# A change to a kernel

A Trainium2 kernel in raw Bass. Each change is traced through the code before it is run; then its result is given, and at the end why.

## The inputs

From the reference program:

~~~python
kernel_name = 'mk_conv_seq_d2_conv_nchw128_r2_482877'
~~~

The reference program's inputs, by name, type and shape:

~~~text
x: float32 [8, 64, 64, 64]
L0_conv_k_td: float32 [9, 64, 64]
L0_conv_k_dt: float32 [9, 64, 64]
L0_conv_k_lr: float32 [9, 64, 64]
L0_conv_k_rl: float32 [9, 64, 64]
L1_conv_gn1_w: float32 [64]
L1_conv_gn1_b: float32 [64]
L1_conv_w_qkv: float32 [384, 64]
L1_conv_w_out: float32 [64, 128]
L1_conv_gn2_w: float32 [64]
L1_conv_gn2_b: float32 [64]
~~~

## The kernel

This version passes the check below. Parts that the changes do not touch are left out, as marked.

~~~python
import numpy as np
import concourse.bass as bass
from concourse import mybir
from contextlib import ExitStack
F32 = mybir.dt.float32
F16 = mybir.dt.float16
ALU = mybir.AluOpType
ACT = mybir.ActivationFunctionType
B, C, H, W = 8, 64, 64, 64
KW = 9
P = 2 * C
J = W // 2
HALO = 2
TAPS = 2 * HALO + 1
ROW = B * J
# ... lines 16 to 18 left out
SLOTS = 3
# ... lines 20 to 26 left out
RAW_B = RAW_ROWS * W + 2
assert H == W and STEPS % BODY == 0 and LONG_BODY == RAW_ROWS * RAW_SLOTS and STEPS % LONG_BODY == 0
HEADS, DH = 4, 32
assert HEADS * DH == P
NW = W * J
CHUNK = 512
NCHUNK = NW // CHUNK
UNITS = 2 * NCHUNK
KBANKS = NW // 2 // P
# ... lines 36 to 41 stand in the diff
TAP_ORDER = (HALO, 0, 1, 3, 4)
def columns(d):
    off = d - HALO
    return slice(max(0, -off), J - max(0, off)), slice(max(0, off), J + min(0, off))
def constants():
    p = np.arange(P)
    head = p // DH
    group = (p % C) // 2
    row = np.arange(SUBS * DH)
    places = SUBS * head[:, None] + (row // DH)[None, :] == (row % DH)[None, :]
    sub, to = np.divmod(np.arange(SUBS * P), P)
    back = (p % DH)[:, None] == (SUBS * head[to] + sub)[None, :]
    return np.concatenate([np.eye(P), head[:, None] == head[None, :], (group[:, None] == group[None, :]) / 4.0,
                           places, back], axis=1).astype(np.float32)
def build(nc, x, k_td, k_dt, k_lr, k_rl, gn1_w, gn1_b, w_qkv, w_out, gn2_w, gn2_b, consts, out):
    with ExitStack() as ctx:
        def sb(name, shape, dt=F32):
            return ctx.enter_context(nc.sbuf_tensor(name, shape, dt))
        def sem(name):
            return ctx.enter_context(nc.semaphore(name))
# ... lines 62 to 64 left out
        nw, nr = 4 * TAPS * P, SLOTS * B * J
# ... lines 66 to 69 left out
        rows_h = sb("rows_h", [P, H, B, J])
        cols_w = sb("cols_w", [P, W * B * J])
        bank = [ctx.enter_context(nc.psum_tensor(f"bank{n}", [P, 512], F32)) for n in range(8)]
        conv = ((bank[0], bank[4], bank[6]), (bank[1], bank[5], bank[7]))
        key_ps, tok_ps, acc_ps, query_ps, small_ps, out_ps = bank[0:2], bank[2], bank[3], bank[4:6], bank[6], bank[7]
        conv_rows = [[c[:, 0:GB * J].rearrange("p (b j) -> p b j", b=GB) for c in conv[g]] for g in range(GROUPS)]
        rows_of = slice(0, C), slice(C, P)
# ... lines 77 to 80 left out
        qp = flat_h[:, 0:2 * UNITS * CHUNK].rearrange("p (r u n) -> p r u n", r=2, u=UNITS)
        recip_b = flat_h[:, 2 * UNITS * CHUNK:3 * UNITS * CHUNK].rearrange("p (u n) -> p u n", u=UNITS)
        proj = flat_h[:, 3 * UNITS * CHUNK:3 * UNITS * CHUNK + 2 * NW].rearrange("p (r n) -> p r n", r=2)
        yn = sb("yn", [P, 2, NW])
        wts = yn[:, :, :].rearrange("p r n -> p (r n)")[:, 0:4 * TAPS * P].rearrange("p (s t n) -> p s t n", s=4, t=TAPS)
        tok = sb("tok", [P, 2, 512])
        kp = sb("kp", [P, 4, 512])
        ex = sb("ex", [P, 4, 512])
        fin = sb("fin", [P, J, W])
# ... lines 90 to 95 stand in the diff
        ident, same_head, group_mean, head_of = (cst[:, 0:P], cst[:, P:2 * P], cst[:, 2 * P:3 * P],
                                                 cst[:, 3 * P:3 * P + SUBS * DH])
        ones = sb("ones", [P, DH])
        row_of_ones = sb("row_of_ones", [P, 512], F16)
        first_rows = sb("first_rows", [P, P], F16)
        minus_one = sb("minus_one", [P, 1])
        part = sb("part", [P, P])
        half = sb("half", [P, B])
        wl = sb("wl", [P, 3, 2, C])
        wol = sb("wol", [C, P])
# ... lines 106 to 110 left out
        w_o = sb("w_o", [P, C])
# ... lines 112 to 122 left out
        den_w = sb("den_w", [P, SUBS * DH])
        kv = sb("kv", [P, P])
        mix = sb("mix", [P, C])
        mix_last = sb("mix_last", [P, C])
        den = sb("den", [P, SUB])
        recip = sb("recip", [P, 2, SUB])
        stats2 = sb("stats2", [P, NCHUNK, 6])
# ... lines 130 to 157 left out
        yn_ready, tok_done, tok_ready = sem("yn_ready"), sem("tok_done"), sem("tok_ready")
        key_done, key_exp, kp_ready, acc_used = sem("key_done"), sem("key_exp"), sem("kp_ready"), sem("acc_used")
        query_done, query_exp, qp_ready = sem("query_done"), sem("query_exp"), sem("qp_ready")
        acc_read, small_done, small_read = sem("acc_read"), sem("small_done"), sem("small_read")
        recip_ready, normed, norm2 = sem("recip_ready"), sem("normed"), sem("norm2")
        bounced = sem("bounced")
        passed = sem("passed")
        var_ready, scale_ready = sem("var_ready"), sem("scale_ready")
        recip_sent = [sem(f"recip_sent{m}") for m in range(2)]
        normed_last, back_loaded, back_done = sem("normed_last"), sem("back_loaded"), sem("back_done")
        tail_done, tail_read = sem("tail_done"), sem("tail_read")
# ... lines 169 to 174 stand in the diff
        def at_least(eng, s, n):
            if not isinstance(n, int) or n > 0:
                eng.wait_ge(s, n)
        def settled(eng):
            eng.sem_inc(passed, 1)
        def load_weights(eng, s, k):
            for pi, po, tap, pair in ((0, 0, 0, 0), (1, 1, 0, 0), (1, 0, 1, 0), (0, 1, 1, 1)):
                n = TAPS - tap
                eng.dma_start(wts[pi * C:(pi + 1) * C, s, pair:pair + n, po * C:(po + 1) * C],
                              k[tap:KW:2, :, :].rearrange("t i o -> i t o")).then_inc(wts_loaded[s], 16)
        def split_weights(eng, k):
# ... lines 186 to 191 left out
            eng.tensor_scalar(w_low[:, k], wts[:, k], LOW_SCALE, None, ALU.mult).then_inc(w_low_ready[k], 1)
        def small_step(b, n):
            if isinstance(b, int):
                return n + 1 if b == 1 else 6 * b - 8 + (n - 3 if b == B + 1 else n + 1)
            return b * 6 + (n - 7)
        def chunk_of(i):
            return slice(i * CHUNK, (i + 1) * CHUNK)
        def has_next(b, cur):
            return cur and not (isinstance(b, int) and b == B - 1)
        def low_of(eng, b, par):
            at_least(eng, high_part, b + 1)
            for n in (slice(0, NW // 2), slice(NW // 2, NW)):
# ... lines 204 to 214 left out
        def one_head(m, h):
            src = bounce[m, SUBS * h:SUBS * (h + 1), :]
            return bass.AP(tensor=src.tensor, offset=src.offset, ap=[[0, DH], [DH * SUB, UNITS // 2], [1, CHUNK]])
        bounce = nc.dram_tensor("bounce", (2, P, SUB), F32).ap()
        block = ctx.enter_context(nc.Block())
        @block.sync
        def _(sp):
            sp.dma_start(row0[0:C, :, 1:1 + W], x[:, :, 0, :].rearrange("b c w -> c b w")).then_inc(row0_loaded, 16)
            sp.dma_start(row0[C:P, :, 0:W], x[:, :, 0, :].rearrange("b c w -> c b w")).then_inc(row0_loaded, 16)
            def load_raw(n, first, last, loaded):
                s, h0 = n % RAW_SLOTS, 1 + n * RAW_ROWS
                for half in range(2):
                    at = 1 - half
                    sp.dma_start(raw[half * C:(half + 1) * C, s, :, at + first * W:at + last * W],
                                 x[:, :, h0 + first:h0 + last, :].rearrange("b c h w -> c b (h w)")).then_inc(loaded, 16)
# ... lines 230 to 245 left out
            for n, v in enumerate((gn1_w, gn1_b, gn2_w, gn2_b)):
                for d in range(2):
                    sp.dma_start(norm[d * C:(d + 1) * C, n:n + 1], v.rearrange("(c a) -> c a", a=1))\
                      .then_inc(norm_loaded, 16)
            def broadcast(c, m):
                at_least(sp, recip_ready, 2 * c + m + 1)
                settled(sp)
                at_least(sp, recip_sent[m], 64 * c)
                settled(sp)
                sp.dma_start(bounce[m], recip[:, m, :]).then_inc(bounced, 16)
                at_least(sp, bounced, 16 * (2 * c + m + 1))
                settled(sp)
                at_least(sp, normed, UNITS * c)
                for h in range(HEADS):
                    sp.dma_start(recip_b[h * DH:(h + 1) * DH, 4 * m:4 * m + 4, :], one_head(m, h))\
                      .then_inc(recip_sent[m], 16)
            def store(c, rows, fin=fin, sides=(0, 1)):
                for d in sides:
                    dst = out[bass.ds(c, 1), :, :, :] if not isinstance(c, int) else out[c:c + 1]
                    dst = dst.rearrange("o c (j d) w -> d (o c) j w", d=2)[d]
                    sp.dma_start(dst[:, rows, :], fin[d * C:(d + 1) * C, rows, :]).then_inc(stored, 16)
            for c in range(2):
                for m in range(2):
                    broadcast(c, m)
            sp.dma_start(back_to_heads, consts[:, 3 * P + SUBS * DH:].rearrange("p (s n) -> p s n", s=SUBS))\
              .then_inc(back_loaded, 16)
            with sp.Fori(0, (B - 4) // 2) as n:
                for i in range(2):
                    c = n * 2 + (2 + i)
                    for m in range(2):
                        broadcast(c, m)
# ... lines 277 to 284 stand in the diff
            store(B - 3, slice(0, J))
            for h, rows in enumerate(HALVES):
                sp.wait_ge(fin_ready, B + h)
                store(B - 2, rows, fin_tail[:, 0])
            for h, rows in enumerate(HALVES):
                sp.wait_ge(last_ready[h], 1)
                store(B - 1, rows, fin_tail[:, 1], (0,))
            sp.wait_ge(stored, 1 + 32 * (B + 2))
        @block.gpsimd
        def _(pool):
# ... lines 295 to 300 left out
            for d in range(2):
                nc.gpsimd.memset(first_rows[d * C:d * C + 1, :], 1.0).then_inc(cleared, 1)
# ... lines 303 to 308 left out
            def scale_of(images, var, ready):
# ... lines 310 to 312 left out
                nc.gpsimd.tensor_scalar(scale1[:, images], scale1[:, images], norm[:, 0:1], 1.0 / PROJ_SCALE, ALU.mult,
                                        ALU.mult).then_inc(ready, 1)
            scale_of(FIRST, var_ready, scale_ready)
            scale_of(REST, rest_var_ready, rest_scale_ready)
            def normalise_units(b, par, m):
                at_least(pool, recip_sent[m], 64 * b)
                for u in range(4 * m, 4 * m + 4):
                    nc.gpsimd.tensor_tensor(qp[:, 1 - par, u, :], qp[:, 1 - par, u, :], recip_b[:, u, :],
                                            ALU.mult).then_inc(normed, 1)
            def scale_of_output(b, par):
# ... lines 323 to 326 left out
                nc.gpsimd.tensor_scalar(scale2[:, par:par + 1], scale2[:, par:par + 1], norm[:, 2:3], None,
                                        ALU.mult).then_inc(scale_ready, 1)
            def scale_and_shift(b, par):
# ... lines 330 to 332 left out
                nc.gpsimd.tensor_scalar(shift2[:, par:par + 1], dev2[:, 3:4], scale2[:, par:par + 1],
                                        norm[:, 3:4], ALU.mult, ALU.add).then_inc(affine_ready, 1)
            def finish(b, par):
                at_least(pool, affine_done, b - 1)
                at_least(pool, stored, b * 32 - 63)
                nc.gpsimd.tensor_tensor(
                    fin[:, :, :].rearrange("p j w -> p w j"),
                    proj[:, par, :].rearrange("p (w j) -> p w j", j=J),
                    cols[:, :, bass.ds(b - 2, 1), :].rearrange("p w o j -> p w (o j)"), ALU.add)\
                    .then_inc(fin_ready, 1)
            def iteration(b, par, cur, prev, pp):
                if has_finished(b):
                    finish(b - 1, 1 - par)
                if prev:
                    normalise_units(b, par, 0)
# ... lines 348 to 354 stand in the diff
            def residual(q):
                pool.wait_ge(affine_done, B - 1 + q // 2)
                rows = slice(q * J // 4, (q + 1) * J // 4)
                last = nc.gpsimd.tensor_tensor(
                    fin_tail[:, 0, rows, :].rearrange("p j w -> p w j"),
# ... lines 360 to 365 stand in the diff
            pool.wait_ge(tail_read, 8)
            scale_of_output(B + 1, 1)
            for q in (1, 2, 3):
                residual(q)
        @block.tensor
        def _(pe):
            for k in range(4):
                rows = (1, 64, 128, 191)[k]
                pe.wait_ge(w_high_ready[k], 1)
                with pe.Fori(0, STEPS - BODY + 1, BODY) as s:
                    for u in range(BODY):
                        for g in range(GROUPS):
                            pe.wait_ge(high_ready[g], s + (rows + u))
                            for part_n, (rows_16, ready, w) in enumerate(
# ... lines 380 to 384 left out
                                for d in TAP_ORDER:
                                    to, of = columns(d)
                                    last = nc.tensor.matmul(conv_rows[g][u % SLOTS][:, :, to], w[:, k, d, :],
# ... lines 388 to 390 left out
                            last.then_inc(conv_done[g], 1)
# ... lines 392 to 394 left out
            for n in range(3):
                nc.tensor.transpose(tok_ps[:, n * P:(n + 1) * P], wl[:, n].rearrange("p d c -> p (d c)"), ident)
            nc.tensor.transpose(acc_ps[:, 0:C], wol[:, :], cst[0:C, 0:C]).then_inc(wt_done, 1)
            def image_mean(n, images, to, ready, done):
                pe.wait_ge(ready, n + 1)
                nc.tensor.matmul(to[:, n * B + images.start:n * B + images.stop], group_mean,
                                 (agg[:, images, 0], spread[:, images])[n], start=True, stop=True).then_inc(done, 1)
            for n in range(2):
                image_mean(n, FIRST, small_ps, stat_ready, stat_done)
            def token_major(b, par, i):
# ... lines 405 to 407 left out
                if first and i < NCHUNK - 1:
# ... lines 409 to 413 left out
                at_least(pe, tok_ready, 4 * b + i)
                for n in range(4):
                    at = (4 * i + n) * P
                    for k in range(2):
                        t = nc.tensor.matmul(tok_ps[:, n * P:(n + 1) * P], split[:, par, k, at:at + P],
                                             ident_16[:, :], start=n == k == 0, stop=k == 1, skip_group_check=True)
                t.then_inc(tok_done, 1)
            def keys(b, par, i):
                at_least(pe, kp_ready, KBANKS * b + 2 * i)
                for d in range(2):
                    nc.tensor.matmul(key_ps[d][:, :], first_rows[rows_of[d], :], row_of_ones[rows_of[d], :],
                                     start=True, stop=False)
                for n in range(4):
                    at = (4 * i + n) * P
                    for k, w in ((0, w_two_high), (0, w_two_low), (1, w_two_high)):
                        for d in range(2):
                            last = nc.tensor.matmul(key_ps[d][:, n * P:(n + 1) * P], split[rows_of[d], par, k, at:at + P],
                                                    w[rows_of[d], 1], start=False, stop=n == 3 and k == 1)
                            if n == 3 and k == 1:
                                last.then_inc(key_done, 1)
            def queries(b, par, i):
                at_least(pe, qp_ready, UNITS * b + 2 * i)
                for d in range(2):
                    nc.tensor.matmul(query_ps[d][:, :], first_rows[rows_of[d], :], row_of_ones[rows_of[d], :],
                                     start=True, stop=False)
                for k, w in ((0, w_two_high), (0, w_two_low), (1, w_two_high)):
                    for d in range(2):
                        last = nc.tensor.matmul(query_ps[d][:, :], w[rows_of[d], 0],
                                                split[rows_of[d], par, k, i * CHUNK:(i + 1) * CHUNK],
                                                start=False, stop=k == 1)
                        if k == 1:
                            last.then_inc(query_done, 1)
            def gather(b, i):
                at_least(pe, kp_ready, KBANKS * b + 2 * i + 2)
                at_least(pe, tok_ready, 4 * b + i + 1)
                if i == 0:
                    at_least(pe, acc_read, b)
                for n in range(4):
                    for d in range(2):
                        nc.tensor.matmul(acc_ps[d * C:(d + 1) * C, 0:P], tok[:, i % 2, n * P + d * C:n * P + (d + 1) * C],
                                         kp[:, (2 * i + d) % 4, n * P:(n + 1) * P],
                                         start=i == 0 and n == 0, stop=i == 3 and n == 3, skip_group_check=True)
                for n in range(4):
                    last = nc.tensor.matmul(acc_ps[DH * n:DH * (n + 1), P:3 * P], ones[:, :],
                                            kp[:, (2 * i + n // 2) % 4, (n % 2) * 2 * P:(n % 2 + 1) * 2 * P],
                                            start=False, stop=i == 3, skip_group_check=True)
                last.then_inc(acc_used, 1)
            def sums(to):
                for d in range(2):
                    nc.tensor.matmul(to[:, 0:P], acc_s[:, d * P:(d + 1) * P], part[:, :],
                                     start=d == 0, stop=d == 1)
                return nc.tensor.matmul(to[:, P:2 * P], w_v[:, :], acc_g[:, :], start=True, stop=True)
            def group_sums(v):
                return nc.tensor.matmul(small_ps[:, 0:1], group_mean, v, start=True, stop=True)
            def small(b, n):
                at_least(pe, small_read, small_step(b, n) - 1)
                if n == 0:
                    at_least(pe, acc_read, b)
                    last = sums(small_ps)
                if n == 2:
                    last = nc.tensor.matmul(small_ps[:, 0:C], kv[:, :], w_o[:, :], start=True, stop=True)
                if n >= 4:
                    at_least(pe, stat_ready, 2 * (b - 2) + n - 1)
                    last = group_sums(agg2[:, 0:1] if n == 4 else dev2[:, 2:3])
                last.then_inc(small_done, 1)
            def denominators(b, par, m):
                at_least(pe, small_read, small_step(b, 2 * m + 1) - 1)
                at_least(pe, qp_ready, UNITS * (b - 1) + 4 * m + 4)
                for s in range(SUBS):
                    for u in range(4):
                        last = nc.tensor.matmul(small_ps[DH * u:DH * (u + 1), 0:SUB], den_w[:, s * DH:(s + 1) * DH],
                                                qp[:, 1 - par, 4 * m + u, s * SUB:(s + 1) * SUB],
                                                start=s == 0, stop=s == SUBS - 1)
                last.then_inc(small_done, 1)
            def output(c, cpar, i):
                at_least(pe, proj_read, NCHUNK * c + i)
                at_least(pe, normed, UNITS * c + 2 * i + 2)
                for d in range(2):
                    last = nc.tensor.matmul(out_ps[d * C:(d + 1) * C, :], mix[:, :],
                                            qp[:, cpar, 2 * i + d, :], start=True, stop=True)
                last.then_inc(proj_done, 1)
            def iteration(b, par, cur, prev, pp):
                for i in range(4):
                    if cur:
                        token_major(b, par, i)
                        keys(b, par, i)
                    if i == 0 and prev and not pp:
                        image_mean(0, REST, out_ps, rest_stat_ready, rest_stat_done)
                    if i < 2 and prev:
                        small(b, 2 * i)
                    if cur and i == 3:
# ... lines 505 to 507 left out
                    if cur:
# ... lines 509 to 511 left out
                    if cur and i in (1, 2):
                        gather(b, i - 1)
                    if i == 0 and prev and not pp:
                        image_mean(1, REST, out_ps, rest_stat_ready, rest_stat_done)
                    if i < 2 and prev:
                        denominators(b, par, i)
                    if i == 0 and pp:
                        output(b - 2, par, 3)
                    if i == 3 and prev:
                        at_least(pe, small_read, small_step(b, 2))
                        if not pp:
                            pe.wait_ge(rest_shift_ready, 1)
                        output(b - 1, 1 - par, 0)
                    if i == 3 and pp:
# ... lines 526 to 532 stand in the diff
                for s in range(SUBS):
                    for u in range(4):
                        last = nc.tensor.matmul(last_den_ps[m][DH * u:DH * (u + 1), 0:SUB],
                                                den_w[:, s * DH:(s + 1) * DH],
# ... lines 537 to 593 stand in the diff
            pe.wait_ge(stat_ready, 2 * B + 2)
            pe.wait_ge(tail_read, 7)
            group_sums(dev2[:, 2:3]).then_inc(tail_done, 1)
        @block.vector
        def _(dve):
            def row_low_part(slot, g, rows):
                gb = slice(g * GB, (g + 1) * GB)
                dve.wait_ge(row_ready[g], rows)
                nc.vector.tensor_tensor(low[:, slot, gb, :], state[:, slot, gb, :],
                                        high[:, slot, gb, :], ALU.subtract).then_inc(low_ready[g], 1)
            def start(g, rows, src):
                gb = slice(g * GB, (g + 1) * GB)
# ... lines 606 to 608 left out
            def step(u, g, rows, add, beside):
                slot = (u + 1) % SLOTS
                gb = slice(g * GB, (g + 1) * GB)
                for to, ready in ((high[:, slot, gb, :], high_ready), (state[:, slot, gb, :], row_ready)):
                    nc.vector.scalar_tensor_tensor(
                        out=to, in0=conv[g][u % SLOTS][:, 0:GB * J].rearrange("p (b j) -> p b j", b=GB), scalar=0.0, in1=add,
# ... lines 615 to 617 left out
            nc.vector.memset(wts[C:P, :, TAPS - 1, 0:C], 0.0)
            nc.vector.memset(wts[0:C, :, 0, C:P], 0.0).then_inc(blanked, 1)
# ... lines 620 to 623 left out
            for k in range(4):
# ... lines 625 to 632 left out
                def steps(n, stat=None):
                    s = n * body
                    down = n * -body + (H - 2)
                    for u in range(body):
# ... lines 637 to 641 left out
                        for g in range(GROUPS):
                            gb = slice(g * GB, (g + 1) * GB)
# ... lines 644 to 672 left out
            def spread_of(images, ps, at):
                link(nc.vector.scalar_tensor_tensor(out=dev[:, images], in0=ps[:, images], scalar=-1.0,
                                                    in1=agg[:, images, 0], op0=ALU.mult, op1=ALU.add), at)
                link(nc.vector.tensor_tensor(dev[:, images], dev[:, images], dev[:, images], ALU.mult), at + 1)
# ... lines 677 to 679 left out
            def shift_of(images, ps, at):
                link(nc.vector.scalar_tensor_tensor(out=shift1[:, images], in0=ps[:, images], scalar=-1.0,
                                                    in1=scale1[:, images], op0=ALU.mult, op1=ALU.mult), at)
# ... lines 683 to 693 left out
            spread_of(FIRST, small_ps, 2).then_inc(stat_ready, 1)
# ... lines 695 to 698 left out
            variance_of(FIRST, small_ps).then_inc(var_ready, 1)
# ... lines 700 to 702 left out
            shift_of(FIRST, small_ps, 4).then_inc(shift_ready, 1)
            dve.wait_ge(shift_ready, 1)
            def normalise(b, par):
                at_least(dve, query_done, UNITS * (b - 1))
                one = lambda v: v[:, bass.ds(b, 1)]
                nc.vector.tensor_scalar(yn[:, par, :].rearrange("p (w j) -> p w j", j=J),
                                        cols[:, :, bass.ds(b, 1), :].rearrange("p w o j -> p w (o j)"),
                                        one(scale1), one(shift1), ALU.mult, ALU.add).then_inc(yn_ready, 1)
            def keys(b, i):
                for m in (2 * i, 2 * i + 1):
                    at_least(dve, key_exp, KBANKS * b + m + 1)
                    at_least(dve, acc_used, 4 * b + m // 2 - 1)
                    nc.vector.scalar_tensor_tensor(out=kp[:, m % 4, :], in0=ex[:, m % 2, :], scalar=1.0,
                                                   in1=key_ps[m % 2][:, :], op0=ALU.min, op1=ALU.max)\
                        .then_inc(kp_ready, 1)
            def queries(b, par, i):
                for u in (2 * i, 2 * i + 1):
                    at_least(dve, query_exp, UNITS * b + u + 1)
                    at_least(dve, proj_done, NCHUNK * (b - 2) + i + 1)
                    nc.vector.scalar_tensor_tensor(out=qp[:, par, u, :], in0=ex[:, 2 + u % 2, :], scalar=1.0,
                                                   in1=query_ps[u % 2][:, :], op0=ALU.min, op1=ALU.max)\
                        .then_inc(qp_ready, 1)
            def small(b, n):
                at_least(dve, small_done, small_step(b, n))
                if n == 0:
                    nc.vector.tensor_tensor(den_w[:, :], small_ps[:, 0:P], head_of, ALU.mult)
                    nc.vector.tensor_tensor(kv[:, :], small_ps[:, P:2 * P], same_head, ALU.mult).then_inc(small_read, 1)
                if n == 2:
                    nc.vector.tensor_copy(mix[:, :], small_ps[:, 0:C]).then_inc(small_read, 1)
                if n == 4:
                    at_least(dve, affine_ready, b - 1)
                    mean2 = small_ps[:, 0:1]
                    nc.vector.tensor_scalar(dev2[:, 3:4], mean2, -1.0, None, ALU.mult)
                    nc.vector.scalar_tensor_tensor(out=dev2[:, 0:1], in0=mean2, scalar=-1.0, in1=agg2[:, 0:1],
                                                   op0=ALU.mult, op1=ALU.add).then_inc(small_read, 1)
                    at_least(dve, small_read, small_step(b, n))
                    nc.vector.tensor_scalar(dev2[:, 2:3], dev2[:, 0:1], dev2[:, 0:1], agg2[:, 1:2],
                                            ALU.mult, ALU.add).then_inc(stat_ready, 1)
                if n == 5:
                    nc.vector.tensor_scalar(dev2[:, 1:2], small_ps[:, 0:1], EPS_GN, None, ALU.add)\
                        .then_inc(small_read, 1)
                if n in (1, 3):
                    m = n // 2
                    at_least(dve, recip_ready, 2 * (b - 1) + m)
                    nc.vector.tensor_scalar(den[:, :], small_ps[:, 0:SUB], EPS_ATTN, None, ALU.add).then_inc(small_read, 1)
                    at_least(dve, small_read, small_step(b, n))
                    at_least(dve, bounced, 16 * (2 * (b - 2) + m + 1))
                    nc.vector.reciprocal(recip[:, m, :], den[:, :]).then_inc(recip_ready, 1)
# ... lines 751 to 754 left out
            def output_stats(b, par, m):
                at_least(dve, proj_read, NCHUNK * (b - 2) + 2 * m + 2)
                for i in (2 * m, 2 * m + 1):
                    last = nc.vector.bn_stats(stats2[:, i, :], proj[:, par, i * CHUNK:(i + 1) * CHUNK])
                if m == 1:
                    last.then_inc(norm2, 1)
                    aggregate_output(norm2, b - 1)
            def rest_of_stats(i):
                if i == 1:
                    for b in range(5, B):
                        last = last_stats(b)
                    link(last, 5)
                if i > 1:
                    for b in ((2, 3, 4), (5, 6, 7))[i - 2]:
                        last = aggregate(b)
                    if i == 3:
                        last.then_inc(rest_stat_ready, 1)
            def iteration(b, par, cur, prev, pp):
                for i in range(4):
                    if cur:
# ... lines 775 to 777 left out
                    if i == 0 and prev and not pp:
                        dve.wait_ge(rest_stat_ready, 1)
                        dve.wait_ge(rest_stat_done, 1)
                        spread_of(REST, out_ps, 6).then_inc(rest_stat_ready, 1)
                    if i < 2 and prev:
                        small(b, 2 * i)
                    if cur:
# ... lines 785 to 787 left out
                    if i == 0 and prev and not pp:
                        dve.wait_ge(rest_stat_done, 2)
                        variance_of(REST, out_ps).then_inc(rest_var_ready, 1)
                    if i < 2 and prev:
# ... lines 792 to 794 left out
                    if cur and not prev:
                        rest_of_stats(i)
                    if i == 1 and prev and not pp:
                        dve.wait_ge(rest_scale_ready, 2)
                        shift_of(REST, out_ps, 8).then_inc(rest_shift_ready, 1)
                        dve.wait_ge(rest_shift_ready, 1)
                    if i == (1 if prev and not pp else 0) and has_next(b, cur):
                        normalise(b + 1, 1 - par)
                    if i == 3 and has_next(b, cur):
                        low_of(dve, b + 1, 1 - par)
            def deviation(step):
                dve.wait_ge(tail_done, step)
                nc.vector.tensor_scalar(dev2[:, 3:4], small_ps[:, 0:1], -1.0, None, ALU.mult)
                nc.vector.scalar_tensor_tensor(out=dev2[:, 0:1], in0=small_ps[:, 0:1], scalar=-1.0, in1=agg2[:, 0:1],
                                               op0=ALU.mult, op1=ALU.add).then_inc(tail_read, 1)
                dve.wait_ge(tail_read, step)
                nc.vector.tensor_scalar(dev2[:, 2:3], dev2[:, 0:1], dev2[:, 0:1], agg2[:, 1:2],
                                        ALU.mult, ALU.add).then_inc(stat_ready, 1)
# ... lines 813 to 818 stand in the diff
            def last_reciprocal(m):
                dve.wait_ge(tail_done, 2 + m)
                sum_ = (den, acc_g)[m]
# ... lines 822 to 858 stand in the diff
                deviation(7)
                variance(8)
                first, second = HALVES
                mine = lambda rows: proj[:, 1, :].rearrange("p (w j) -> p w j", j=J)[:, :, rows]
                dve.wait_ge(last_read, NCHUNK)
                dve.wait_ge(scale_ready, 2 * (B + 1))
                nc.vector.tensor_scalar(shift2[:, 1:2], dev2[:, 3:4], scale2[:, 1:2], norm[:, 3:4], ALU.mult, ALU.add)\
                    .then_inc(affine_ready, 1)
                nc.vector.scalar_tensor_tensor(out=fin_tail[:, 1, first, :].rearrange("p j w -> p w j"), in0=mine(first),
                                               scalar=scale2[:, 1:2], in1=cols[:, :, B - 1, first], op0=ALU.mult,
# ... lines 869 to 872 left out
            for i in range(NCHUNK):
                w = slice(i * CHUNK // J, (i + 1) * CHUNK // J)
                nc.vector.tensor_scalar(yn[:, 0, i * CHUNK:(i + 1) * CHUNK].rearrange("p (w j) -> p w j", j=J),
                                        cols[:, w, 0, :], scale1[:, 0:1], shift1[:, 0:1], ALU.mult, ALU.add)\
                    .then_inc(yn_ready, 1)
                n = chunk_of(i)
                dve.wait_ge(yn_ready, i + 1)
                if i == NCHUNK - 1:
# ... lines 881 to 883 left out
                nc.vector.tensor_tensor(split[:, 0, 1, n], yn[:, 0, n], split[:, 0, 0, n],
                                        ALU.subtract).then_inc(low_part if i == NCHUNK - 1 else first_low, 1)
# ... lines 886 to 888 left out
        def _(act):
            load_weights(act, 0, k_td)
            def down(slot, n, between=lambda: None):
                for g in range(GROUPS):
                    gb = slice(g * GB, (g + 1) * GB)
                    act.wait_ge(high_ready[g], n)
                    act.activation(high_down[:, slot, gb, :], high[:, slot, gb, :], ACT.Copy,
# ... lines 896 to 900 left out
            def save(slot, to):
                act.activation(to, state[:, slot, :, :], ACT.Copy).then_inc(saved, 1)
            def scatter(pw, u, n=0):
                ph, jh = u % 2, n * -3 + (H // 2 - 1 - (u + 1) // 2)
                dst = cols_w[ph * C:(ph + 1) * C, :].rearrange("p (w two b j) -> p w two b j", two=2, b=B, j=J)
                dst = dst[:, :, pw, :, bass.ds(jh, 1)].rearrange("p w b o -> p (o b) w")
                s = act.activation(dst, state[pw * C:(pw + 1) * C, (u + 1) % SLOTS, :, :], ACT.Copy)
# ... lines 908 to 932 left out
            act.activation(w_two[:, :, :].rearrange("p q n -> p (q n)"), tok_ps[:, 0:2 * P], ACT.Copy, scale=PROJ_SCALE)
            act.activation(w_two_high[:, :, :].rearrange("p q n -> p (q n)"), tok_ps[:, 0:2 * P], ACT.Copy,
                           scale=PROJ_SCALE)
            act.activation(w_v[:, :], tok_ps[:, 2 * P:3 * P], ACT.Copy, scale=PROJ_SCALE)
            act.activation(ident_16[:, :], ident, ACT.Copy)
            act.activation(w_o[:, :], acc_ps[:, 0:C], ACT.Copy).then_inc(wt_ready, 1)
            def high_of_cols(b, par, n, ready):
                w = slice(n.start // J, n.stop // J)
                act.activation(split[:, par, 0, n].rearrange("p (w j) -> p w j", j=J), cols[:, w, b, :], ACT.Identity,
                               bias=shift1[:, b:b + 1], scale=scale1[:, b:b + 1]).then_inc(ready, 1)
            def high_of(b, par):
                at_least(act, yn_ready, b + NCHUNK)
                act.activation(split[:, par, 0], yn[:, par], ACT.Copy).then_inc(high_part, 1)
            def tokens(b, i):
                at_least(act, tok_done, 4 * b + i + 1)
                at_least(act, acc_used, 4 * b + i - 1)
                act.activation(tok[:, i % 2, :], tok_ps[:, :], ACT.Copy).then_inc(tok_ready, 1)
            def gathered(b):
                at_least(act, acc_used, 4 * b)
                at_least(act, small_read, small_step(b, 0) - 1)
                act.activation(acc_g[:, :], acc_ps[:, 0:P], ACT.Copy)
                act.activation(acc_s[:, :], acc_ps[:, P:3 * P], ACT.Copy).then_inc(acc_read, 1)
            def collect(c, cpar, chunks):
                for i in chunks:
                    at_least(act, proj_done, NCHUNK * c + i + 1)
                    if i == 0:
                        at_least(act, fin_ready, c)
                    act.activation(proj[:, cpar, i * CHUNK:(i + 1) * CHUNK], out_ps[:, :], ACT.Copy)\
                       .then_inc(proj_read, 1)
            def iteration(b, par, cur, prev, pp):
                for i in range(4):
                    if i == 0 and prev:
                        gathered(b)
                    if cur:
                        tokens(b, i)
                        for m in (2 * i, 2 * i + 1):
                            at_least(act, key_done, KBANKS * b + m + 1)
                            at_least(act, kp_ready, KBANKS * b + m - 1)
                            act.activation(ex[:, m % 2, :], key_ps[m % 2][:, :], ACT.Exp, bias=minus_one[:, :])\
                               .then_inc(key_exp, 1)
                    if cur:
                        for u in (2 * i, 2 * i + 1):
                            at_least(act, query_done, UNITS * b + u + 1)
                            at_least(act, qp_ready, UNITS * b + u - 1)
                            act.activation(ex[:, 2 + u % 2, :], query_ps[u % 2][:, :], ACT.Exp, bias=minus_one[:, :])\
                               .then_inc(query_exp, 1)
                    if i == 0 and pp:
                        collect(b - 2, par, (2, 3))
                    if i == 0 and has_finished(b):
                        affine(b - 1, 1 - par, slice(0, J))
                    if i == 2 and has_next(b, cur):
                        high_of(b + 1, 1 - par)
                if prev:
                    collect(b - 1, 1 - par, (0,) if isinstance(b, int) and b == B - 1 else (0, 1))
            def affine(b, par, rows):
                at_least(act, affine_ready, b)
                part_o = proj[:, par, :].rearrange("p (w j) -> p w j", j=J)[:, :, rows]
                act.activation(part_o, part_o, ACT.Identity, bias=shift2[:, par:par + 1],
# ... lines 991 to 1006 stand in the diff
                act.wait_ge(affine_ready, B + 1)
                act.wait_ge(last_read, NCHUNK)
                part_o = proj[:, 1, :].rearrange("p (w j) -> p w j", j=J)[:, :, second]
                act.activation(part_o, part_o, ACT.Identity, bias=shift2[:, 1:2], scale=scale2[:, 1:2])\
                   .then_inc(last_affine, 1)
                act.wait_ge(last_sum, 1)
                act.activation(fin_tail[:, 1, first, :], fin_tail[:, 1, first, :], ACT.Identity, bias=shift2[:, 1:2],
                               scale=1.0).then_inc(last_ready[0], 1)
                for h, rows in enumerate(HALVES):
                    act.wait_ge(last_ready[h], 1)
                    dst = out[B - 1:B].rearrange("o c (j d) w -> d (o c) j w", d=2)[1]
                    act.dma_start(dst[:, rows, :], fin_tail[C:P, 1, rows, :]).then_inc(stored, 16)
            act.wait_ge(shift_ready, 1)
            for i in range(NCHUNK):
                high_of_cols(0, 0, chunk_of(i), high_part if i == NCHUNK - 1 else first_high)
# ... lines 1022 to 1025 left out
def kernel(**inputs):
# ... lines 1027 to 1033 left out
    args.append(nc.dram_tensor("out", (B, C, H, W), F32, kind="ExternalOutput").ap())
# ... lines 1035 to 1037 left out
~~~

## The check

Each version is built for the chip and then run in the instruction-level simulator with its race detector on. The run must end, and the outputs must be finite and agree with the reference within bounds. A version can fail by a data race, a semaphore race, a deadlock, NaN or inf, wrong values, a read of memory that it has not written, or a refusal by the build. The simulator fills memory that was never written with NaN and refuses most reads of bytes that still belong to an earlier tile. The race detector takes semaphore waits and drains, with what follows from them, as order. Queue order serves between TensorE's matmuls and transposes, except in the row-tile case below; on another engine it does not order a compute instruction's write after an earlier compute instruction's read, whatever the distance. It also counts as data races, when nothing orders them, two engines on one PSUM bank and 32-partition quadrant, reads included; two matmuls from different row tiles of one tiling mode into one bank and quadrant; and two Pool instructions in which different Q7 cores both read or both write the same 16 partitions, the cores being counted from each operand's start partition. A wait on an engine's compute instruction covers its earlier compute instructions. Most reads of SBUF or PSUM bytes last written under another tensor's name are refused, padding included.

## Change 1, to the kernel above

~~~diff
--- before.py
+++ after.py
@@ -36,6 +36,7 @@
 EPS_GN, EPS_ATTN = 1e-5, 1e-6
 SUBS = 4
 SUB = CHUNK // SUBS
+LAST_ORDER = (0, 1, 3, 2)
 HALVES = slice(0, J // 2), slice(J // 2, J)
 BLOCKS = STEPS // BODY
 FIRST, REST = slice(0, 2), slice(2, B)
@@ -90,6 +91,7 @@
         fin_tail = recip_b.rearrange("p u n -> p (u n)").rearrange("p (c j w) -> p c j w", c=2, j=J)
         back_to_heads = scan_rows[:, 0:SUBS * P].rearrange("p (s n) -> p s n", s=SUBS)
         back_ps = (key_ps[0], key_ps[1], query_ps[0], query_ps[1], acc_ps, key_ps[0], key_ps[1], query_ps[0])
+        back_before_ps = (key_ps[0], key_ps[1], tok_ps, query_ps[0])
         last_den_ps = (small_ps, acc_ps)
         last_ps = (out_ps, tok_ps, query_ps[1], acc_ps)
         cst = sb("cst", [P, 3 * P + SUBS * DH])
@@ -169,6 +171,7 @@
         last_stated = sem("last_stated")
         last_out, last_read, last_sum, last_affine = (sem("last_out"), sem("last_read"), sem("last_sum"),
                                                       sem("last_affine"))
+        normed_before, back_copied, normed_late = sem("normed_before"), sem("back_copied"), sem("normed_late")
         last_ready = [sem(f"last_ready{h}") for h in range(2)]
         proj_done, proj_read = sem("proj_done"), sem("proj_read")
         affine_ready, affine_done, fin_ready = sem("affine_ready"), sem("affine_done"), sem("fin_ready")
@@ -277,8 +280,7 @@
                     at_least(sp, fin_ready, n * 2 + (i + 2))
                     settled(sp)
                     store(n * 2 + i, slice(0, J))
-            for m in range(2):
-                broadcast(B - 2, m)
+            broadcast(B - 2, 0)
             sp.wait_ge(fin_ready, B - 2)
             store(B - 4, slice(0, J))
             sp.wait_ge(fin_ready, B - 1)
@@ -348,7 +350,7 @@
                 if pp:
                     at_least(pool, small_read, small_step(b, 5))
                     scale_and_shift(b, par)
-                if prev:
+                if prev and has_next(b, cur):
                     normalise_units(b, par, 1)
             batches(pool, iteration)
             finish(B - 1, 1)
@@ -360,6 +362,10 @@
                     proj[:, 0, :].rearrange("p (w j) -> p w j", j=J)[:, :, rows], cols[:, :, B - 2, rows], ALU.add)
                 if q % 2:
                     last.then_inc(fin_ready, 1)
+            for u in (6, 7):
+                pool.wait_ge(back_copied, u - 5)
+                nc.gpsimd.tensor_tensor(qp[:, 1, u, :], qp[:, 1, u, :], recip_b[:, u, :], ALU.mult)\
+                    .then_inc(normed_late, 1)
             pool.wait_ge(tail_read, 6)
             scale_and_shift(B, 0)
             residual(0)
@@ -526,7 +532,7 @@
                         small(b, 5)
                     if cur and i == 3:
                         gather(b, 3)
-                    if i == 3 and prev:
+                    if i == 3 and prev and has_next(b, cur):
                         output(b - 1, 1 - par, 1)
             batches(pe, iteration)
             def last_denominators(m):
@@ -537,57 +543,65 @@
                                                 qp[:, 1, 4 * m + u, s * SUB:(s + 1) * SUB],
                                                 start=s == 0, stop=s == SUBS - 1)
                 last.then_inc(tail_done, 1)
-            def reciprocals_back(m):
-                pe.wait_ge(recip_ready, 2 * (B - 1) + m + 1)
+            def reciprocals_back(c, m, to):
+                pe.wait_ge(recip_ready, 2 * c + m + 1)
                 for s in range(SUBS):
                     for u in range(4):
                         here = slice(DH * u, DH * (u + 1))
-                        last = nc.tensor.matmul(back_ps[4 * m + u][:, s * SUB:(s + 1) * SUB], back_to_heads[here, s, :],
+                        last = nc.tensor.matmul(to[u][:, s * SUB:(s + 1) * SUB], back_to_heads[here, s, :],
                                                 recip[here, m, :], start=True, stop=True)
                 last.then_inc(back_done, 1)
             def one_before_last(i):
-                pe.wait_ge(normed, UNITS * (B - 2) + 2 * i + 2)
                 for d in range(2):
-                    last = nc.tensor.matmul((out_ps, tok_ps)[i - 2][d * C:(d + 1) * C, :], mix[:, :], qp[:, 0, 2 * i + d, :],
-                                            start=True, stop=True)
+                    last = nc.tensor.matmul((small_ps, out_ps, tok_ps)[i - 1][d * C:(d + 1) * C, :], mix[:, :],
+                                            qp[:, 0, 2 * i + d, :], start=True, stop=True)
                 last.then_inc(proj_done, 1)
             def last_output(i):
-                pe.wait_ge(normed_last, 2 * i + 2)
                 for d in range(2):
                     last = nc.tensor.matmul(last_ps[i][d * C:(d + 1) * C, :], mix_last[:, :], qp[:, 1, 2 * i + d, :],
                                             start=True, stop=True)
                 last.then_inc(last_out, 1)
+            pe.wait_ge(back_loaded, 16)
+            pe.wait_ge(kp_ready, KBANKS * B)
+            pe.wait_ge(tok_ready, 4 * B)
+            pe.wait_ge(qp_ready, UNITS * B - 1)
+            reciprocals_back(B - 2, 1, back_before_ps)
             pe.wait_ge(acc_read, B)
-            pe.wait_ge(kp_ready, KBANKS * B)
-            sums(key_ps[0]).then_inc(tail_done, 1)
+            pe.wait_ge(qp_ready, UNITS * B)
+            sums(query_ps[1]).then_inc(tail_done, 1)
+            pe.wait_ge(small_read, small_step(B - 1, 5))
+            pe.wait_ge(normed, UNITS * (B - 2) + 4)
+            one_before_last(1)
             pe.wait_ge(tail_read, 1)
-            pe.wait_ge(qp_ready, UNITS * B)
-            pe.wait_ge(small_read, small_step(B - 1, 5))
             pe.wait_ge(proj_read, NCHUNK * (B - 2) + 2)
-            for m in range(2):
-                last_denominators(m)
+            last_denominators(0)
+            pe.wait_ge(normed_before, 2)
+            one_before_last(2)
+            last_denominators(1)
             pe.wait_ge(tail_read, 2)
             nc.tensor.matmul(small_ps[:, 0:C], kv[:, :], w_o[:, :], start=True, stop=True).then_inc(tail_done, 1)
-            pe.wait_ge(back_loaded, 16)
-            reciprocals_back(0)
-            one_before_last(2)
-            pe.wait_ge(tok_ready, 4 * B)
+            pe.wait_ge(normed_before, 4)
             one_before_last(3)
+            reciprocals_back(B - 1, 0, back_ps[0:4])
             pe.wait_ge(normed_last, 3)
             pe.wait_ge(tail_read, 3)
-            reciprocals_back(1)
+            reciprocals_back(B - 1, 1, back_ps[4:8])
             pe.wait_ge(tail_read, 4)
             pe.wait_ge(proj_read, NCHUNK * (B - 2) + 3)
             last_output(0)
             pe.wait_ge(stat_ready, 2 * B - 1)
             group_sums(agg2[:, 0:1]).then_inc(tail_done, 1)
             pe.wait_ge(proj_read, NCHUNK * (B - 1))
+            pe.wait_ge(normed_last, 4)
             last_output(1)
-            last_output(2)
+            pe.wait_ge(normed_last, 5)
+            pe.wait_ge(normed_late, 2)
+            last_output(3)
             pe.wait_ge(stat_ready, 2 * B)
             pe.wait_ge(tail_read, 5)
             group_sums(dev2[:, 2:3]).then_inc(tail_done, 1)
-            last_output(3)
+            pe.wait_ge(normed_last, 6)
+            last_output(2)
             pe.wait_ge(stat_ready, 2 * B + 1)
             pe.wait_ge(tail_read, 6)
             group_sums(agg2[:, 0:1]).then_inc(tail_done, 1)
@@ -813,6 +827,10 @@
             def variance(step):
                 dve.wait_ge(tail_done, step)
                 nc.vector.tensor_scalar(dev2[:, 1:2], small_ps[:, 0:1], EPS_GN, None, ALU.add).then_inc(tail_read, 1)
+            def normalised_before_last(u):
+                dve.wait_ge(back_done, 1)
+                nc.vector.tensor_tensor(qp[:, 0, u, :], qp[:, 0, u, :], back_before_ps[u - 4][:, :], ALU.mult)\
+                    .then_inc(normed_before, 1)
             def stats_before_last(i):
                 dve.wait_ge(proj_read, NCHUNK * (B - 2) + i + 1)
                 return nc.vector.bn_stats(stats2[:, i, :], proj[:, 0, chunk_of(i)])
@@ -822,37 +840,40 @@
                 nc.vector.tensor_scalar(sum_[:, :], last_den_ps[m][:, 0:SUB], EPS_ATTN, None, ALU.add)\
                     .then_inc(tail_read, 1)
                 dve.wait_ge(tail_read, 2 + m)
-                dve.wait_ge(bounced, 16 * (2 * (B - 2) + m + 1))
+                if m == 0:
+                    dve.wait_ge(bounced, 16 * (2 * (B - 2) + 1))
                 nc.vector.reciprocal(recip[:, m, :], sum_[:, :]).then_inc(recip_ready, 1)
             def last_normalised(u):
-                dve.wait_ge(back_done, u // 4 + 1)
+                dve.wait_ge(back_done, u // 4 + 2)
                 nc.vector.tensor_tensor(qp[:, 1, u, :], qp[:, 1, u, :], back_ps[u][:, :], ALU.mult).then_inc(normed_last, 1)
             def tail():
+                stats_before_last(0)
+                for u in (4, 5):
+                    normalised_before_last(u)
                 dve.wait_ge(tail_done, 1)
-                nc.vector.tensor_tensor(den_w[:, :], key_ps[0][:, 0:P], head_of, ALU.mult)
-                nc.vector.tensor_tensor(kv[:, :], key_ps[0][:, P:2 * P], same_head, ALU.mult).then_inc(tail_read, 1)
-                stats_before_last(0)
+                nc.vector.tensor_tensor(den_w[:, :], query_ps[1][:, 0:P], head_of, ALU.mult)
+                nc.vector.tensor_tensor(kv[:, :], query_ps[1][:, P:2 * P], same_head, ALU.mult).then_inc(tail_read, 1)
+                for u in (6, 7):
+                    normalised_before_last(u)
+                last_reciprocal(0)
                 stats_before_last(1)
-                for m in range(2):
-                    last_reciprocal(m)
+                last_reciprocal(1)
                 dve.wait_ge(tail_done, 4)
                 nc.vector.tensor_copy(mix_last[:, :], small_ps[:, 0:C]).then_inc(tail_read, 1)
                 for u in (0, 1):
                     last_normalised(u)
                 stats_before_last(2)
-                for u in (2, 3):
-                    last_normalised(u)
+                last_normalised(2)
                 stats_before_last(3).then_inc(norm2, 1)
                 aggregate_output(norm2, B - 1)
-                for u in (4, 5):
+                for u in (3, 4):
                     last_normalised(u)
                 dve.wait_ge(affine_ready, B - 1)
                 deviation(5)
-                for u in (6, 7):
-                    last_normalised(u)
+                last_normalised(5)
                 variance(6)
-                for i in range(NCHUNK):
-                    dve.wait_ge(last_out, i + 1)
+                for n, i in enumerate(LAST_ORDER):
+                    dve.wait_ge(last_out, n + 1)
                     nc.vector.bn_stats(stats2[:, i, :], last_ps[i][:, :]).then_inc(last_stated, 1)
                 aggregate_output(last_stated, NCHUNK)
                 dve.wait_ge(affine_ready, B)
@@ -991,16 +1012,20 @@
                                scale=scale2[:, par:par + 1]).then_inc(affine_done, 1)
             def tail():
                 gathered(B)
-                collect(B - 2, 0, (1,))
-                affine(B - 1, 1, slice(0, J))
-                for i in (2, 3):
+                for i in (1, 2, 3):
                     act.wait_ge(proj_done, NCHUNK * (B - 2) + i + 1)
-                    act.activation(proj[:, 0, chunk_of(i)], (out_ps, tok_ps)[i - 2][:, :], ACT.Copy).then_inc(proj_read, 1)
+                    act.activation(proj[:, 0, chunk_of(i)], (small_ps, out_ps, tok_ps)[i - 1][:, :], ACT.Copy)\
+                       .then_inc(proj_read, 1)
+                    if i == 1:
+                        affine(B - 1, 1, slice(0, J))
+                act.wait_ge(back_done, 3)
+                for u in (6, 7):
+                    act.activation(recip_b[:, u, :], back_ps[u][:, :], ACT.Copy).then_inc(back_copied, 1)
                 act.wait_ge(fin_ready, B - 1)
-                for i in range(NCHUNK):
-                    act.wait_ge(last_stated, i + 1)
+                for n, i in enumerate(LAST_ORDER):
+                    act.wait_ge(last_stated, n + 1)
                     act.activation(proj[:, 1, chunk_of(i)], last_ps[i][:, :], ACT.Copy).then_inc(last_read, 1)
-                    if i == 1:
+                    if n == 1:
                         for rows in HALVES:
                             affine(B, 0, rows)
                 first, second = HALVES
~~~

### Trace

1. The diff, hunk by hunk.
- `LAST_ORDER = (0, 1, 3, 2)` sets the order of the last image's chunks.
- `back_before_ps = (bank0, bank1, bank2, bank4)`.
- Semaphores `normed_before`, `back_copied`, `normed_late` are added.
- SP: only `broadcast(B - 2, 0)` remains for c = 6.
- Pool: `normalise_units(b, par, 1)` is skipped at b = 7. Units 6 and 7 of `qp[:, 1]` are multiplied by `recip_b` after `back_copied`.
- PE: `output(6, 0, 1)` leaves the loop, and the tail is reordered over banks 0 to 7.
- DVE: `normalised_before_last(4..7)`, new `sums` bank (bank5), reordered tail.
- ACT: chunks 1 to 3 of image 6 come from banks 6, 7, 2. Banks of units 6 and 7 are copied to `recip_b`. The last chunks follow `LAST_ORDER`.

2. Which iterations lose the second half? `has_next(b, cur)` is false for the integer b = 7 (B - 1), and also when `cur` is false. With `prev` true, b = 7 handles image 6 (`1 - par` = 0). So `normalise_units(7, 1, 1)` goes, which is image 6 units 4 to 7. If `batches` ran an iteration 8 with cur false, its m = 0 half would also have needed a `normed` count for image 7, which `normed_last` serves instead. `batches` is left out; the tails (`gathered(B)`, `finish(B - 1, 1)`) show that the loop ends at 7.

3. `normed` counts. Image c gives 8. After image 5: 48. Image 6 m = 0 gives 52 = `UNITS * (B - 2) + 4`. `output(6, 0, 0)` in iteration 7 waits for 50. `one_before_last(1)` waits for 52 and reads units 2 and 3. These close. SP's `broadcast(6, 0)` waits `normed` ≥ 48.

4. `bounced` and `recip_sent`. `bounced` after c = 6, m = 0 is 16 × 13 = 208. `last_reciprocal(0)` waits 16 × (12 + 1) = 208 before it rewrites `recip[:, 0]`. For m = 1 the old reader was SP; the new reader is PE in `reciprocals_back(6, 1)`. DVE waits `tail_done` ≥ 3 in `last_reciprocal(1)`, incremented after that matmul on the in-order PE, so the overwrite is ordered. In iteration 7, `small(7, 3)` waits `bounced` ≥ 16 × (2·5 + 2) = 192, c = 5's value. `recip_ready` reaches 14 after image 6; `reciprocals_back(6, 1)` waits 2·6 + 2 = 14. `last_reciprocal` makes 15 and 16; the waits 2·7 + 1 and 2·7 + 2 match. Does another count of `bounced` or `recip_sent[1]` expect the missing DMA? The SP end waits `stored` only, and no printed tail line waits on `recip_sent[1]`.

5. `back_loaded`. The load into `scan_rows` is issued on SP before the Fori and PE waits 16. PE waits for this earlier than before, and nothing in the load depends on the tail.

6. The first reciprocals: banks 0, 1, 2, 4. Banks 0 and 1 were last read by ACT Exp and DVE key min/max; `kp_ready` ≥ 64 (KBANKS = NW/2/P = 2048/256 = 8, times 8) covers DVE, and each DVE item waits `key_exp`, hence ACT. Bank 2 was last read by `tokens(7, 3)`, which is `tok_ready` 32. Bank 4 is `query_ps[0]`, used by even units; unit 6 gives `qp_ready` = 63 = `UNITS * B - 1`. Unit 6 was read by ACT first, then DVE, both covered. Bank 5 is not touched. The matmul is K = 32 at row tile 32u, M = 128. Each u has its own bank, and all four s of one bank use the same row tile, so two row tiles never share a bank.

 But earlier matmuls in these banks come from full-K or 64-row tiles, and `keys` uses `rows_of[d]` per bank. Their completion is known through the reader waits, so no overlap is left. `out_ps`, `small_ps` and `acc_ps` are not in this set.

7. Values: `recip[here, m, :]` has row 4h + sub in one group u. `back_to_heads` gives the spread for unit 4m + u. The units of `back_before_ps[u - 4]` are 4..7, with u index 0..3, m = 1. This matches `last_normalised`'s use for image 7. `back_done` counts: 1 after this, 2 after image 7 m = 0, 3 after m = 1. `last_normalised(u)` waits u // 4 + 2: 2, then 3. ACT's wait 3 matches.

8. DVE `normalised_before_last` has SBUF `qp` and one PSUM input, legal. Does `qp[:, 0, 4..7]` still have another reader? The denominators of image 6 m = 1 read them in `denominators(7, ., 1)`; `recip_ready` = 14 follows from `small_done` of that. DVE itself waited on that `small_done` in `small(7, 3)`. The write of `qp[:, 0, u]` was by DVE in iteration 6, and its completion is observed through PE's `qp_ready` ≥ 8·6 + 8 wait in `denominators(7, ., 1)`. Ordered.

9. The `sums` in bank 5. PE waits `acc_read` ≥ 8 and `qp_ready` ≥ 64. Unit 7's Exp was waited on by DVE. So bank 5 is free. `sums(to)` uses `part`, `acc_s`, `acc_g`, `w_v`, all K = 128. `tail_done` = 1. DVE reads `query_ps[1][:, 0:256]` after it. `den_w` is overwritten while a reader exists? Its last reader is `denominators(7, ., 1)`, whose `small_done` DVE waited on. `kv`'s last reader, `small(7, 2)`, is likewise covered. `tail_read` = 1.

10. `one_before_last(1)` writes bank 6, `small_ps`. The wait `small_read` ≥ `small_step(7, 5)` covers DVE's reads there: that is the last small step. It reads `mix[:, :]`, written by DVE at `small(7, 2)`; `small_read` at 5 is later, covered. `proj_done`: before it, `output(6, 0, 0)` gives 4·6 + 1 = 25; now 26. ACT waits 24 + 1 + 1 = 26 for i = 1. Then ACT copies `small_ps` into `proj[:, 0, chunk 1]`, `proj_read` to 26.
 `last_denominators(0)` writes `small_ps` after `proj_read` ≥ 24 + 2 = 26. Is `proj_read` 25 produced? The iteration-7 `collect(6, 0, (0,))` gives it. So closed. M = 64 outputs at d·64 use column tiles with full K; no row-tile conflict.

11. Does PE's `proj_read` ≥ 26 wait cycle? ACT needs `gathered(B)`, which waits `acc_used` ≥ 32 and `small_read` ≥ `small_step(8, 0) - 1`. For b == B the value is 6·8 − 8 + 1 = 41, minus 1 is 40, which is `small_step(7, 5)` = 42 − 8 + 6 = 40. Then `proj_done` 26. PE before it waits only DVE loop values and `normed` 52, which needs Pool's `normalise_units(7, 1, 0)`. No cycle. In DVE's tail, `stats_before_last(0)` waits `proj_read` 25, from ACT's iteration 7. Fine.

12. `one_before_last(2)` writes bank 7 (`out_ps`) once `normed_before` ≥ 2 (units 4, 5). Bank 7's previous reader is ACT's `collect(6, 0, (0,))`, `proj_read` 25, covered by PE's wait 26. `proj_done` = 27. DVE units 4, 5 are before `tail_done` 1 in DVE's queue and need only `back_done` 1. Good.
 `last_denominators(1)` writes bank 3, `acc_ps`, at 0:128. Bank 3 was read by `gathered(B)`; `acc_read` ≥ 8 covers. `tail_done`: 1 sums, 2 den(0), 3 den(1), 4 mix. `last_reciprocal(m)` waits 2 + m.

13. The deadlock around `small_ps` again: PE waits `tail_read` ≥ 2. DVE: `tail_read` 1, units 6, 7, `last_reciprocal(0)` reads bank 6 → `tail_read` 2, then waits `bounced` 208, which was met already by SP (`normed` 52 implies it). Then PE writes `mix_last` product in bank 6 and `tail_done` 4. `stats_before_last(1)` waits `proj_read` 26. Then `last_reciprocal(1)`: `tail_done` 3, reads bank 3 into `acc_g`. `acc_g` was read by the PE `sums`; complete by `tail_done` ≥ 1. ACT wrote `acc_g`, and PE's `acc_read` orders it. `tail_read` 3; copy → 4. `tail_done` 4 needs only `tail_read` 2.

14. `one_before_last(3)` writes bank 2 after `normed_before` ≥ 4. DVE unit 6 read `back_before_ps[2]` = bank 2, complete by count 3. The waits on `normed_before` count DVE in-order increments. `proj_done` = 28.
 `reciprocals_back(7, 0, banks 0, 1, 4, 5)`: banks 0, 1 last read by units 4, 5, bank 4 by unit 7; `normed_before` 4 covers. Bank 5 was read by DVE for `den_w`/`kv`, `tail_read` ≥ 1, covered. Row tiles: `sums` in bank 5 is K = 128 and was read already. `recip_ready` ≥ 15. `back_done` 2.

15. `reciprocals_back(7, 1, (acc_ps, bank0, bank1, bank4))` after `normed_last` ≥ 3 (units 0, 1, 2 read banks 0, 1, 4) and `tail_read` ≥ 3 (bank 3 read). Does DVE reach `last_normalised(2)`? It precedes with `stats_before_last(2)`, `proj_read` 27, ACT's copy of bank 7. ACT's copy follows `affine(B - 1, 1, ...)`, which waits `affine_ready` ≥ 7. That comes from Pool `scale_and_shift` of iteration 7, before Pool's `finish` and the new wait on `back_copied`. So it proceeds. The old order put `affine` after chunk 1 too.
 The unit assignments: u = 4 → bank 3, 5 → bank 0, 6 → bank 1, 7 → bank 4.

16. ACT copies after `back_done` 3: banks 1 and 4 into `recip_b[:, 6..7]`. `recip_b` overlays `fin_tail`: `recip_b` u n is 8·512 = 4096; `fin_tail` c = 2, J·W = 2048 each. Units 6, 7 occupy 3072 to 4095, the second half of `fin_tail[:, 1]`. Who else touches those bytes? `fin_tail[:, 1, second]` is rows 16 to 31, offset 2048 + 1024 = 3072. So exactly `second`. Writers there: the last image's second half, on Pool or DVE, after `last_affine`; the `last_sum` lines lie partly unseen.
 The previous contents of `recip_b[:, 6..7]`: DMA of `broadcast(5, 1)`, waited by Pool in `normalise_units(6, 0, 1)` (`recip_sent[1]` ≥ 384) and read by Pool. Is the ACT write ordered after that read? `normed` 48 → SP `broadcast(6, 0)` waits → `normed` 52 → PE → `proj_done` → ACT. Transitive, also `recip_sent[0]` to Pool. Closed.

17. Pool's multiply: `pool.wait_ge(back_copied, u - 5)`: 1 and 2. It reads `recip_b` and `qp[:, 1, 6..7]`, all SBUF. Was `qp[:, 1, 6/7]` written by DVE (iteration 7) and read by PE `last_denominators(1)`? `back_done` 3 follows PE's denominators and `recip_ready` 16, and PE waited `qp_ready` 64. Transitively ordered through ACT. `normed_late` 2 lets `last_output(3)` read units 6, 7.
 `residual(0)` writes `fin_tail[:, 0, 0:8]`, elements 0 to 511, unit 0: image 6's `recip_b` unit 0, read by Pool itself at `normalise_units(7, 1, 0)`. A Pool write after a Pool read needs order. It waits `affine_done` ≥ 7, given by ACT's `affine(7, 1)` (image 5). The wait for 7 lies beyond the first-half affine of image 6, issued after `last_stated` 2. That chain includes `normed` 52, so it covers Pool's earlier read.

18. The last outputs. `last_output(0)` → bank 7 after `proj_read` 27; `last_output(1)` → bank 2 after 28, units 2, 3 by `normed_last` 4. `last_output(3)` → bank 3, whose reader was unit 4 (`normed_last` 5). `last_output(2)` → bank 5, reader unit 3 (count 4), operands by count 6. The PE order 0, 1, 3, 2 equals `LAST_ORDER`, so each `last_out` count names the right bank.

19. Cycle test over that stretch. DVE: unit 2, stats 3 (`proj_read` 28), aggregate, units 3, 4, `deviation(5)`, unit 5, `variance(6)`. PE: `stat_ready` 15, `tail_done` 5, `normed_last` 4 and 5 (before `deviation(5)` on DVE), `normed_late` 2, `stat_ready` 16, `tail_done` 6, `normed_last` 6 (before `variance(6)`). ACT copies before waiting `fin_ready` 7; Pool does `finish` before waiting `back_copied`. No cycle.

20. Same-engine write after read on DVE: `stats_before_last(0)` now runs ahead of `tail_done` 1 and writes `stats2[:, 0]`, which image 5's aggregate read. Is that read finished? The aggregate lines and the later call sites of `small` on DVE are left out. `small(7, 5)` on DVE must wait `small_done` 40, and PE's matmul for it waits `stat_ready`, incremented behind the aggregate. That orders it. `den` is rewritten after `tail_done` 2, which follows PE's wait for `recip_ready` 14, so the earlier reciprocal's read is over.

21. PSUM neighbours: ACT reads banks 1 and 4 while DVE may read banks 3, 5, 0 and 6 and PE may write 7, 6 and 2. All are distinct at each time. DVE and ACT reads of `last_ps` are ordered by `last_stated`.

22. Forecast: no count, bank or alias fails in the printed lines. The riskiest new access is ACT's copy into `recip_b[:, 6:8]`, over `fin_tail` bytes; `act.wait_ge(back_done, 3)` and the `normed` chain close it. The next is `small_ps` carrying chunk 1, closed by `pe.wait_ge(proj_read, NCHUNK * (B - 2) + 2)`. A pass is expected, with some doubt from the omitted lines.

Verdict before the run: it passes the check (chance of passing: 82 in 100).

### Result

The version passed the check.

## Why change 1 passed

A near version failed with a data race:

~~~text
RaceCondition: Single-core race (core 0)
READ(rows_h) without proper synchronization with prior op WRITE(rows_h) which is Pool instruction #97, but this READ is only synchronized with Pool instructions through #96.
Prior Instruction I-480 :  PL TensorTensor out=[dt.float32@rows_h_set+1024:[[16384, 128], [1, 512]]] in=[dt.float32@rows_h_set+1024:[[16384, 128], [1, 512]], dt.float32@rows_h_set+9216:[[16384, 128], [1, 512]]] op=AluOpType.mult  update:S[normed]++1
[cut]
~~~

From that version to this one:

~~~diff
--- before.py
+++ after.py
@@ -571,4 +571,5 @@
             sums(query_ps[1]).then_inc(tail_done, 1)
             pe.wait_ge(small_read, small_step(B - 1, 5))
+            pe.wait_ge(normed, UNITS * (B - 2) + 4)
             one_before_last(1)
             pe.wait_ge(tail_read, 1)
~~~

The easiest break is chunk 1 of image 6. Its matmul leaves `output(b - 1, 1 - par, 1)`, which in the kernel before waited for `UNITS * c + 2 * i + 2` = 48 + 4 = 52 on `normed`. The new `one_before_last(i)` has no wait in its body. In the tail, `pe.wait_ge(normed, UNITS * (B - 2) + 4)` supplies the same 52, ahead of the read of `qp[:, 0, 2]` and `qp[:, 0, 3]`.

The near version lacks only that line. Its message names a Pool multiply writing `rows_h_set+1024`, which is `qp[:, 0, 2]`, with its second input at 9216 = 8192 + 1024, `recip_b` unit 2. The read is likely the first matmul of `one_before_last(1)`; the cut message does not name it. PE's last `normed` wait there is 50, from `output(6, 0, 0)`, covering units 0 and 1. That fits "only synchronized with Pool instructions through #96", unit 2 being #97. The waits on `small_read` and `qp_ready` do not cover this write.

The deciding rule comes from the code's counts and the message: a read on another engine needs a wait that reaches that write. The Trainium skill's architecture page likewise says that engines synchronize only through semaphores.

On a chip. No chip run of this version is shown, and a pass in the simulator leaves that open.

The trace in hindsight. The forecast was right. Step 3 decided it: 48 after image 5, 50 for `output(6, 0, 0)`, 52 for `one_before_last(1)`. Step 22 ranked other accesses as riskier.

Step 17 is false where it says `affine_done` ≥ 7 is "given by ACT's `affine(7, 1)` (image 5)". `finish(B - 1, 1)` waits for 6 for image 5, so 7 is the first half of image 6, as that step's later sentence has it. Step 11 is false where it says that PE before this point "waits only DVE loop values and `normed` 52": the tail also waits for `back_loaded`, `tok_ready` and `acc_read`, the last from ACT's `gathered(B)`. ACT runs `gathered(B)` before its wait for `proj_done` 26, so there is still no cycle.

Steps 2 (`batches`), 16 (part of the `last_sum` lines) and 20 (the aggregate) rested on left-out lines. The pass settles, in the simulator only, the doubts about the loop's end, the `recip_b` overlay and the `stats2` rewrite.

To carry over. When a matmul moves out of a loop helper into a tail helper with no wait of its own, recompute the count of the operand's producer semaphore that the old helper waited for, and find a wait in the tail that reaches it before the first read.
